# Moving the gather-index staging of the edge loops from the Vector engine to GpSimd

A Trainium2 kernel in raw Bass, reviewed for correctness before it was run.

## The reference

~~~python
import numpy as np
import jax
import jax.numpy as jnp
def _softmax(x, axis=-1):
    return jax.nn.softmax(x, axis=axis)
def _gelu(x):
    return jax.nn.gelu(x, approximate=True)
def _silu(x):
    return jax.nn.silu(x)
def _sigmoid(x):
    return jax.nn.sigmoid(x)
def _layernorm(x, axis=-1, eps=1e-05):
    m = jnp.mean(x, axis=axis, keepdims=True)
    v = jnp.var(x, axis=axis, keepdims=True)
    return (x - m) / jnp.sqrt(v + eps)
def _scatter_add(tgt, idx, src, axis=0):
    return tgt.at[idx].add(src)
def _segment_sum(src, seg, n):
    return jax.ops.segment_sum(src, seg, n)
kernel_name = 'mk_gnn_resnorm_d2_gnn_r8_67eeed'
def setup_inputs(seed: int=0):
    np.random.seed(seed)
    _w = jnp.asarray
    def _rec_inputs():
        import jax
        import jax.numpy as jnp
        _gk = jax.random.key(seed)
        x = -0.0009044 + 1 * jax.random.normal(jax.random.fold_in(_gk, 1), (12500, 16), jnp.float32)
        _s = jax.random.randint(jax.random.fold_in(_gk, 2), (200000,), 0, 12500, jnp.int32)
        _d = jax.random.randint(jax.random.fold_in(_gk, 3), (200000,), 0, 12500, jnp.int32)
        _loop = jnp.arange(12500, dtype=jnp.int32)
        src = jnp.concatenate([_s, _d, _loop])
        dst = jnp.concatenate([_d, _s, _loop])
        _o = jnp.argsort(dst, stable=True)
        src = src[_o]
        dst = dst[_o]
        edge_attr_8 = -0.00019784 + 0.999804 * jax.random.normal(jax.random.fold_in(_gk, 12), (412500, 8), jnp.float32)
        edge_weight = jax.random.uniform(jax.random.fold_in(_gk, 14), (412500,), jnp.float32, 0.0, 1)
        return (x, src, dst, edge_attr_8, edge_weight)
    x, src, dst, edge_attr_8, edge_weight = _rec_inputs()
    def _L0_gnn_setup():
        import jax, jax.numpy as jnp
        import numpy as np
        N_NODES = 12500
        N_EDGES = 400000
        F_IN = 16
        F_HID = 32
        def _gcn_conv(x, row, col, edge_w, W, b, num_nodes):
            loop = jnp.arange(num_nodes)
            r = jnp.concatenate([row, loop])
            c = jnp.concatenate([col, loop])
            ew = jnp.concatenate([edge_w, jnp.ones((num_nodes,), dtype=edge_w.dtype)])
            deg = jax.ops.segment_sum(ew, c, num_segments=num_nodes)
            dis = jnp.where(deg > 0, jax.lax.rsqrt(deg), 0.0)
            norm = dis[r] * ew * dis[c]
            xw = x @ W.T
            msg = xw[r] * norm[:, None]
            out = jax.ops.segment_sum(msg, c, num_segments=num_nodes)
            return out + b
        key = jax.random.key(seed)
        ks = jax.random.split(key, 8)
        x = jax.random.normal(ks[0], (N_NODES, F_IN), dtype=jnp.float32)
        edge_index = jax.random.randint(ks[1], (2, N_EDGES), 0, N_NODES, dtype=jnp.int64)
        edge_w = jax.random.uniform(ks[2], (N_EDGES,), dtype=jnp.float32)
        W1 = jax.random.normal(ks[3], (F_HID, F_IN), dtype=jnp.float32) * 0.1
        b1 = jax.random.normal(ks[4], (F_HID,), dtype=jnp.float32) * 0.1
        W2 = jax.random.normal(ks[5], (F_IN, F_HID), dtype=jnp.float32) * 0.1
        b2 = jax.random.normal(ks[6], (F_IN,), dtype=jnp.float32) * 0.1
        return {'x': x, 'edge_index': edge_index, 'edge_w': edge_w, 'W1': W1, 'b1': b1, 'W2': W2, 'b2': b2, 'num_nodes': N_NODES}
    _L0_gnn_all = _L0_gnn_setup()
    _L0_gnn_in = {k: v for k, v in _L0_gnn_all.items() if k in ('W1', 'b1', 'W2', 'b2')}
    del _L0_gnn_all
    def _L1_gnn_setup():
        import jax, jax.numpy as jnp
        import numpy as np
        N = 6250
        E = 100000
        S = 2
        D_NODE_IN, D_EDGE_IN, D, H, D_OUT = (16, 8, 64, 64, 16)
        LN_EPS = 1e-05
        def _mlp(x, w0, b0, w1, b1):
            return jax.nn.silu(x @ w0 + b0) @ w1 + b1
        def _ln(x, g, b):
            m = jnp.mean(x, axis=-1, keepdims=True)
            v = jnp.var(x, axis=-1, keepdims=True)
            return (x - m) * jax.lax.rsqrt(v + LN_EPS) * g + b
        key = jax.random.key(seed)
        ks = iter(jax.random.split(key, 40))
        p = lambda shape: jax.random.normal(next(ks), shape, dtype=jnp.float32) * 0.1
        inp = {'node_feat': jax.random.normal(next(ks), (N, D_NODE_IN), dtype=jnp.float32), 'edge_feat': jax.random.normal(next(ks), (E, D_EDGE_IN), dtype=jnp.float32), 'senders': jax.random.randint(next(ks), (E,), 0, N, dtype=jnp.int32), 'receivers': jax.random.randint(next(ks), (E,), 0, N, dtype=jnp.int32), 'node_enc_w0': p((D_NODE_IN, H)), 'node_enc_b0': p((H,)), 'node_enc_w1': p((H, D)), 'node_enc_b1': p((D,)), 'node_enc_g': jnp.ones((D,), jnp.float32), 'node_enc_beta': jnp.zeros((D,), jnp.float32), 'edge_enc_w0': p((D_EDGE_IN, H)), 'edge_enc_b0': p((H,)), 'edge_enc_w1': p((H, D)), 'edge_enc_b1': p((D,)), 'edge_enc_g': jnp.ones((D,), jnp.float32), 'edge_enc_beta': jnp.zeros((D,), jnp.float32), 'edge_blk_w0': p((S, 3 * D, H)), 'edge_blk_b0': p((S, H)), 'edge_blk_w1': p((S, H, D)), 'edge_blk_b1': p((S, D)), 'edge_blk_g': jnp.ones((S, D), jnp.float32), 'edge_blk_beta': jnp.zeros((S, D), jnp.float32), 'node_blk_w0': p((S, 2 * D, H)), 'node_blk_b0': p((S, H)), 'node_blk_w1': p((S, H, D)), 'node_blk_b1': p((S, D)), 'node_blk_g': jnp.ones((S, D), jnp.float32), 'node_blk_beta': jnp.zeros((S, D), jnp.float32), 'dec_w0': p((D, H)), 'dec_b0': p((H,)), 'dec_w1': p((H, D_OUT)), 'dec_b1': p((D_OUT,))}
        return inp
    _L1_gnn_all = _L1_gnn_setup()
    _L1_gnn_in = {k: v for k, v in _L1_gnn_all.items() if k in ('node_enc_w0', 'node_enc_b0', 'node_enc_w1', 'node_enc_b1', 'node_enc_g', 'node_enc_beta', 'edge_enc_w0', 'edge_enc_b0', 'edge_enc_w1', 'edge_enc_b1', 'edge_enc_g', 'edge_enc_beta', 'edge_blk_w0', 'edge_blk_b0', 'edge_blk_w1', 'edge_blk_b1', 'edge_blk_g', 'edge_blk_beta', 'node_blk_w0', 'node_blk_b0', 'node_blk_w1', 'node_blk_b1', 'node_blk_g', 'node_blk_beta', 'dec_w0', 'dec_b0', 'dec_w1', 'dec_b1')}
    del _L1_gnn_all
    return {'x': x, 'src': src, 'dst': dst, 'edge_attr_8': edge_attr_8, 'edge_weight': edge_weight, 'L0_gnn_W1': _L0_gnn_in['W1'], 'L0_gnn_b1': _L0_gnn_in['b1'], 'L0_gnn_W2': _L0_gnn_in['W2'], 'L0_gnn_b2': _L0_gnn_in['b2'], 'L1_gnn_node_enc_w0': _L1_gnn_in['node_enc_w0'], 'L1_gnn_node_enc_b0': _L1_gnn_in['node_enc_b0'], 'L1_gnn_node_enc_w1': _L1_gnn_in['node_enc_w1'], 'L1_gnn_node_enc_b1': _L1_gnn_in['node_enc_b1'], 'L1_gnn_node_enc_g': _L1_gnn_in['node_enc_g'], 'L1_gnn_node_enc_beta': _L1_gnn_in['node_enc_beta'], 'L1_gnn_edge_enc_w0': _L1_gnn_in['edge_enc_w0'], 'L1_gnn_edge_enc_b0': _L1_gnn_in['edge_enc_b0'], 'L1_gnn_edge_enc_w1': _L1_gnn_in['edge_enc_w1'], 'L1_gnn_edge_enc_b1': _L1_gnn_in['edge_enc_b1'], 'L1_gnn_edge_enc_g': _L1_gnn_in['edge_enc_g'], 'L1_gnn_edge_enc_beta': _L1_gnn_in['edge_enc_beta'], 'L1_gnn_edge_blk_w0': _L1_gnn_in['edge_blk_w0'], 'L1_gnn_edge_blk_b0': _L1_gnn_in['edge_blk_b0'], 'L1_gnn_edge_blk_w1': _L1_gnn_in['edge_blk_w1'], 'L1_gnn_edge_blk_b1': _L1_gnn_in['edge_blk_b1'], 'L1_gnn_edge_blk_g': _L1_gnn_in['edge_blk_g'], 'L1_gnn_edge_blk_beta': _L1_gnn_in['edge_blk_beta'], 'L1_gnn_node_blk_w0': _L1_gnn_in['node_blk_w0'], 'L1_gnn_node_blk_b0': _L1_gnn_in['node_blk_b0'], 'L1_gnn_node_blk_w1': _L1_gnn_in['node_blk_w1'], 'L1_gnn_node_blk_b1': _L1_gnn_in['node_blk_b1'], 'L1_gnn_node_blk_g': _L1_gnn_in['node_blk_g'], 'L1_gnn_node_blk_beta': _L1_gnn_in['node_blk_beta'], 'L1_gnn_dec_w0': _L1_gnn_in['dec_w0'], 'L1_gnn_dec_b0': _L1_gnn_in['dec_b0'], 'L1_gnn_dec_w1': _L1_gnn_in['dec_w1'], 'L1_gnn_dec_b1': _L1_gnn_in['dec_b1']}
def reference(x, src, dst, edge_attr_8, edge_weight, L0_gnn_W1, L0_gnn_b1, L0_gnn_W2, L0_gnn_b2, L1_gnn_node_enc_w0, L1_gnn_node_enc_b0, L1_gnn_node_enc_w1, L1_gnn_node_enc_b1, L1_gnn_node_enc_g, L1_gnn_node_enc_beta, L1_gnn_edge_enc_w0, L1_gnn_edge_enc_b0, L1_gnn_edge_enc_w1, L1_gnn_edge_enc_b1, L1_gnn_edge_enc_g, L1_gnn_edge_enc_beta, L1_gnn_edge_blk_w0, L1_gnn_edge_blk_b0, L1_gnn_edge_blk_w1, L1_gnn_edge_blk_b1, L1_gnn_edge_blk_g, L1_gnn_edge_blk_beta, L1_gnn_node_blk_w0, L1_gnn_node_blk_b0, L1_gnn_node_blk_w1, L1_gnn_node_blk_b1, L1_gnn_node_blk_g, L1_gnn_node_blk_beta, L1_gnn_dec_w0, L1_gnn_dec_b0, L1_gnn_dec_w1, L1_gnn_dec_b1):
    import jax
    import jax.numpy as jnp
    def _L0_gnn_ref(x, edge_index, edge_w, W1, b1, W2, b2, num_nodes):
        import jax, jax.numpy as jnp
        import numpy as np
        N_NODES = 12500
        N_EDGES = 400000
        F_IN = 16
        F_HID = 32
        def _gcn_conv(x, row, col, edge_w, W, b, num_nodes):
            loop = jnp.arange(num_nodes)
            r = jnp.concatenate([row, loop])
            c = jnp.concatenate([col, loop])
            ew = jnp.concatenate([edge_w, jnp.ones((num_nodes,), dtype=edge_w.dtype)])
            deg = jax.ops.segment_sum(ew, c, num_segments=num_nodes)
            dis = jnp.where(deg > 0, jax.lax.rsqrt(deg), 0.0)
            norm = dis[r] * ew * dis[c]
            xw = x @ W.T
            msg = xw[r] * norm[:, None]
            out = jax.ops.segment_sum(msg, c, num_segments=num_nodes)
            return out + b
        row, col = (edge_index[0], edge_index[1])
        h = _gcn_conv(x, row, col, edge_w, W1, b1, num_nodes)
        h = jax.nn.relu(h)
        out = _gcn_conv(h, row, col, edge_w, W2, b2, num_nodes)
        return out
    def _L1_gnn_ref(node_feat, edge_feat, senders, receivers, node_enc_w0, node_enc_b0, node_enc_w1, node_enc_b1, node_enc_g, node_enc_beta, edge_enc_w0, edge_enc_b0, edge_enc_w1, edge_enc_b1, edge_enc_g, edge_enc_beta, edge_blk_w0, edge_blk_b0, edge_blk_w1, edge_blk_b1, edge_blk_g, edge_blk_beta, node_blk_w0, node_blk_b0, node_blk_w1, node_blk_b1, node_blk_g, node_blk_beta, dec_w0, dec_b0, dec_w1, dec_b1):
        import jax, jax.numpy as jnp
        import numpy as np
        N = 6250
        E = 100000
        S = 2
        D_NODE_IN, D_EDGE_IN, D, H, D_OUT = (16, 8, 64, 64, 16)
        LN_EPS = 1e-05
        def _mlp(x, w0, b0, w1, b1):
            return jax.nn.silu(x @ w0 + b0) @ w1 + b1
        def _ln(x, g, b):
            m = jnp.mean(x, axis=-1, keepdims=True)
            v = jnp.var(x, axis=-1, keepdims=True)
            return (x - m) * jax.lax.rsqrt(v + LN_EPS) * g + b
        num_nodes = node_feat.shape[0]
        n = _ln(_mlp(node_feat, node_enc_w0, node_enc_b0, node_enc_w1, node_enc_b1), node_enc_g, node_enc_beta)
        e = _ln(_mlp(edge_feat, edge_enc_w0, edge_enc_b0, edge_enc_w1, edge_enc_b1), edge_enc_g, edge_enc_beta)
        for s in range(S):
            ce = jnp.concatenate([e, n[senders], n[receivers]], axis=-1)
            e = e + _ln(_mlp(ce, edge_blk_w0[s], edge_blk_b0[s], edge_blk_w1[s], edge_blk_b1[s]), edge_blk_g[s], edge_blk_beta[s])
            agg = jax.ops.segment_sum(e.astype(jnp.float32), receivers, num_segments=num_nodes)
            cn = jnp.concatenate([n, agg.astype(n.dtype)], axis=-1)
            n = n + _ln(_mlp(cn, node_blk_w0[s], node_blk_b0[s], node_blk_w1[s], node_blk_b1[s]), node_blk_g[s], node_blk_beta[s])
        return _mlp(n, dec_w0, dec_b0, dec_w1, dec_b1)
    edge_index = jnp.stack([src, dst])
    x = _layernorm(x + _L0_gnn_ref(x, edge_index, edge_weight, L0_gnn_W1, L0_gnn_b1, L0_gnn_W2, L0_gnn_b2, 12500), axis=-1)
    x = _layernorm(x + _L1_gnn_ref(x, edge_attr_8, src, dst, L1_gnn_node_enc_w0, L1_gnn_node_enc_b0, L1_gnn_node_enc_w1, L1_gnn_node_enc_b1, L1_gnn_node_enc_g, L1_gnn_node_enc_beta, L1_gnn_edge_enc_w0, L1_gnn_edge_enc_b0, L1_gnn_edge_enc_w1, L1_gnn_edge_enc_b1, L1_gnn_edge_enc_g, L1_gnn_edge_enc_beta, L1_gnn_edge_blk_w0, L1_gnn_edge_blk_b0, L1_gnn_edge_blk_w1, L1_gnn_edge_blk_b1, L1_gnn_edge_blk_g, L1_gnn_edge_blk_beta, L1_gnn_node_blk_w0, L1_gnn_node_blk_b0, L1_gnn_node_blk_w1, L1_gnn_node_blk_b1, L1_gnn_node_blk_g, L1_gnn_node_blk_beta, L1_gnn_dec_w0, L1_gnn_dec_b0, L1_gnn_dec_w1, L1_gnn_dec_b1), axis=-1)
    return x
_drawn_inputs = setup_inputs
def setup_inputs(seed=0):
    import zlib
    import numpy as np
    out = dict(_drawn_inputs(seed))
    spreads = {'L1_gnn_node_enc_g': (1.0, 0.2),
     'L1_gnn_node_enc_beta': (0.0, 0.1),
     'L1_gnn_edge_enc_g': (1.0, 0.2),
     'L1_gnn_edge_enc_beta': (0.0, 0.1),
     'L1_gnn_edge_blk_g': (1.0, 0.2),
     'L1_gnn_edge_blk_beta': (0.0, 0.1),
     'L1_gnn_node_blk_g': (1.0, 0.2),
     'L1_gnn_node_blk_beta': (0.0, 0.1)}
    factors = {'edge_weight': 8.0,
     'L0_gnn_W1': 7.766,
     'L1_gnn_node_blk_b0': 39.916,
     'L1_gnn_node_blk_b1': 27.2}
    for name, (base, spread) in spreads.items():
        noise = np.random.default_rng([zlib.crc32(name.encode()), seed]).standard_normal(out[name].shape)
        drawn = base * np.exp(spread * noise) if base else spread * noise
        out[name] = jnp.asarray(drawn.astype(out[name].dtype))
    for name, factor in factors.items():
        out[name] = (out[name] * factor).astype(out[name].dtype)
    return out
~~~

## The kernel before

This version passed the check below.

Parts that the change does not touch are left out, as marked.

~~~python
import itertools
import concourse.bass as bass
from concourse import mybir
from contextlib import ExitStack
F32, I32, BF16, F16 = mybir.dt.float32, mybir.dt.int32, mybir.dt.bfloat16, mybir.dt.float16
ACT = mybir.ActivationFunctionType
ALU = mybir.AluOpType
AX = mybir.AxisListType
N = 12500
E = 412500
C = 98
NP = 128 * C
G = 8
NIT = 404
NT = NIT * G
NIST = 403
NB = 26
NTP = 128 * NB
NTL = NT - (NB - 1) * 128
TABW = 258
EPS = 1e-5
MAGIC = 1597463007.0
XP = 3
GL, GN = 14, 7
ROUND = 12582912.0
SLOT_TILE = [(s // 2) + 4 * (s % 2) for s in range(G)]
TILE_SLOT = [SLOT_TILE.index(t) for t in range(G)]
# ... lines 28 to 32 left out
class Mark:
    def __init__(self, sem):
        self.sem, self.base = sem, 0
    def __call__(self, n):
        return self.sem, self.base + n
    def passed(self, n):
        self.base += n
def bc(ap, shape):
    return ap.to_broadcast(shape)
def build(nc, a, out):
    ctx = ExitStack()
    with ctx:
        def sbuf(c, name, shape, dt=F32):
            return c.enter_context(nc.sbuf_tensor(name, shape, dt))
        def dram(name, shape, dt=F32):
            return nc.dram_tensor(name, shape, dt, kind="Internal").ap()
        def mark(name):
            return Mark(ctx.enter_context(nc.semaphore(name)))
# ... lines 51 to 69 left out
        pair = [ctx.enter_context(nc.psum_tensor(f"pair{i}", [128, 1024], F32)) for i in range(3)]
        ps = [pair[i // 2][:, 512 * (i % 2):512 * (i % 2) + 512] for i in range(6)]
        psw = ctx.enter_context(nc.psum_tensor("psw", [128, 1024], F32))
# ... lines 73 to 114 left out
        NA = sbuf(ctx, "NA", [128, C, 128])
# ... lines 116 to 118 left out
        def lasts_ahead(F):
            E = {80: 16, 64: 20, 16: 24}[F]
# ... lines 121 to 142 left out
        def tables():
            with ExitStack() as c:
# ... lines 145 to 185 left out
                HIT, CUM, BEST, ROW, TI, GI, ZERO, CN, ES, CHAIN, CAR, TAB, SOLO = range(1, 14)
                P_HIST, P_OFF, P_ROW, P_COL = range(1, 5)
                G_IOTA, G_TRI = 6, 7
# ... lines 189 to 339 left out
        def weights():
            with ExitStack() as c:
# ... lines 342 to 344 left out
                DC = 7
# ... lines 346 to 364 left out
                SPLITS = [(e_b1[i], b1t[i], 64, 8) for i in range(3)] + [(n_b1[i], b1t[3 + i], 64, 8) for i in range(3)] + [
# ... lines 366 to 384 left out
                N_SP, N_ACT, N_ZERO = 6 * 3 + 2 * 8, 4 + 2 + 12 + 4 + 4 + 8 + 5 + 12 + 1, 8
                def sp(eng):
# ... lines 387 to 391 left out
                    eng.dma_start(ew[:, :], a["ew_s"]).then_inc(d_out.sem, 16)
                    eng.dma_start(srcT[:, :], a["src_s"]).then_inc(d_out.sem, 16)
                    eng.dma_start(dl_d.rearrange("(p n) -> p n", p=128), dlb.rearrange("p q e -> p (q e)")).then_inc(d_out.sem, 16)
                    for i in range(6):
# ... lines 396 to 457 left out
                def pool(eng):
                    eng.memset(blank[:, :], 0.0).then_inc(g_blank.sem, 1)
                    for n in range(C // DC):
# ... lines 461 to 463 left out
                        for q in range(DC):
                            eng.indirect_dma_start(
                                out=gd[k][:, q, :], out_offset=None, in_=tab_d,
                                in_offset=bass.IndirectOffsetOnAxis(ap=tidx[:, n * DC + q:n * DC + q + 1], axis=0)).then_inc(d_gd[k].sem, 16)
                def pe(eng):
                    eng.wait_ge(*d_w(16 * N_SP))
# ... lines 470 to 574 left out
        def drive(eng, step, tail):
            for j in range(19):
                step(j, j // 8, j % 8)
            with eng.Fori(2, (NIST - 3) // 8) as i:
                for b in range(3, 11):
                    step(i * 8 + b, i, b)
            for j in range(NIST, NIST + tail):
                step(j, j // 8, j % 8)
        def turns(k, d):
            return (NIST - k + d - 1) // d
        def stage(j, off):
            return not isinstance(j, int) or 0 <= j - off < NIST
        def done(eng, sem, j, off):
            v = j - (off - 1)
            if not isinstance(v, int) or v > 0:
                eng.wait_ge(sem.sem, v + sem.base)
        def landed(eng, sems, n, i, b, off):
            d = len(sems)
            gen = i * (8 // d) + (b - off) // d
            if not isinstance(gen, int) or gen >= 0:
                m = sems[(b - off) % d]
                eng.wait_ge(m.sem, (gen + 1) * (16 * n) + m.base)
        def halves(eng, m, j, off, n):
            v = (j - off) * 2 + n
            if not isinstance(v, int) or v > 0:
                eng.wait_ge(m.sem, v + m.base)
        def settle(eng, sem):
            eng.sem_inc(sem, 1)
        iow8 = bc(iow[:, :].rearrange("p (o e) -> p o e", o=1), [128, G, 128])
        def onehot(eng, P, columns, j):
            return eng.tensor_tensor(P[:, :, :], bc(columns.rearrange("p (o e) -> p o e", o=1), [128, G, 128]),
                                     bc(dlT[:, bass.ds(j * G, G)].rearrange("p (s o) -> p s o", o=1), [128, G, 128]),
                                     ALU.is_equal)
        L_BW, L_Z, L_PT, L_PRE = 2, 2, 3, 4
        v_p, p_seg, a_seg, a_h, p_pre, p_x, a_sq, v_ln, v_msg = [
            mark(f"e_{n}") for n in ("vp", "pseg", "aseg", "ah", "ppre", "px", "asq", "vln", "vmsg")]
        v_pt, p_rt, a_rt, v_sum, a_zr = [mark(f"e_{n}") for n in ("vpt", "prt", "art", "vsum", "azr")]
        p_u, v_red, v_tab = [mark(f"e_{n}") for n in ("pu", "vred", "vtab")]
        s_m = [ctx.enter_context(nc.semaphore(f"e_mark{b}")) for b in range(2)]
        v_ix, s_blank = mark("e_vix"), mark("e_blank")
        s_g, s_z, s_so, s_ro, s_dl = [[mark(f"e_{n}{b}") for b in range(m)]
                                      for n, m in (("g", 8), ("z", 8), ("so", 2), ("ro", 4), ("dl", 2))]
        def edge_loop(tag, FG, table, seg_d, mlp=None, attr=False, expand=False, zsrc=None, zw=None, zout=None, ew2=None, counted=None, held=None, xp=0):
            L_GA = 2 if expand else 3
            L_LN, L_SEG = (6, 8) if mlp else (5, 6)
            L_ST = L_SUM = L_SEG + 1
            AHEAD = 3 if expand else 8 - L_LN
            GA = G - xp
            near = held is not None
            FS = (64 if mlp else 0) + (FG if ew2 is not None else 0)
            FM = FS - FG if ew2 is not None else 64
            SP_ = 128 if FS == 80 else FS
            seg_rows = seg_d.rearrange("w t f -> w (t f)")
            with ExitStack() as c:
                def many(name, shape, dt=F32, n=2):
                    return [sbuf(c, f"{tag}_{name}{b}", shape, dt) for b in range(n)]
                def landings(name, n):
                    return [Mark(c.enter_context(nc.semaphore(f"{tag}_{name}{b}"))) for b in range(n)]
                columns = psw[:, 512:640] if expand else ps[4][:, 0:128]
                L_DONE = L_SUM + 1 if mlp and zout is not None and not attr else L_ST
                ix = many("ix", [128, G], I32, n=8)
                gt = many("gt", [128, G, FG], n=8)
                thin = near and not mlp
                P = many("P", [128, G, 128], BF16 if thin else F32)
                R = many("R", [128, G, FS])
                sg = many("sg", [128, G * FS])
                if mlp:
                    hT, sq = many("hT", [128, 512]), many("sq", [128, G, 64])
                    ss, vv, yy, tt, mq = [sbuf(c, f"{tag}_{n}", [128, G]) for n in ("ss", "vv", "yy", "tt", "mq")]
                    summed = zout is not None and not attr
                    DZ = 8 if summed else 4
                    s_zt = s_z[0:DZ]
                    zt = many("z", [16 if attr else 128, 512], n=DZ)
                if expand:
                    Pt, dl = many("Pt", [128, G * 128], BF16), many("dl", [128, 2 * G * 128], BF16)
                    Bw = many("Bw", [128, G, 192], BF16, n=4)
                    s_bw = landings("bw", 4)
                if held is not None:
                    Oh, dl = many("Oh", [128, GN, xp * 128], BF16), many("dl", [128, 2 * xp * 128], F16)
                    part = [sbuf(c, f"{tag}_part{k}", [128, GN, FG, GL], BF16) for k in range(3)]
# ... lines 655 to 657 left out
                    rest = sbuf(c, f"{tag}_rest", [128, G, FG])
                if zout is not None:
                    rT = many("rT", [128, 512], n=4)
                if attr:
# ... lines 662 to 664 left out
                def windows(eng, which, j, b, first):
                    k = (b - L_BW) % 4
                    done(eng, p_pre, j, L_BW + 4)
                    settle(eng, s_m[0])
                    _, at = nc.values_load_multi_w_load_instructions(
                        basei[0:1, bass.ds((j - L_BW) * G + first, 4)], engines=[which], min_val=0, max_val=N * 192,
                        skip_runtime_bounds_check_because="a tile's first dst is a node's number")
                    for t in range(4):
                        eng.dma_start(Bw[k][:, first + t, :], tb_f[bass.ds(at[t], 128 * 192)].rearrange("(p f) -> p f", f=192)
                                      ).then_inc(s_bw[k].sem, 16)
                def load_z(eng, j, b):
# ... lines 676 to 678 left out
                    else:
                        done(eng, p_pre, j, L_Z + DZ)
                    settle(eng, s_m[0])
                    src = a["attr_t"] if attr else zsrc
                    eng.dma_start(zt[k][:, :], src[bass.ds(j - L_Z, 1), :, :].rearrange("o p n -> p (o n)")).then_inc(s_z[k].sem, 16)
                def sp(eng):
                    if held is not None:
                        eng.dma_start(seg64_d[:, NT - 96:NT, :], bc(none_d.rearrange("w (o f) -> w o f", o=1), [128, 96, 64])
                                      ).then_inc(s_blank.sem, 16)
                    def step(j, i, b):
                        if stage(j, 0) and expand and b % 2 == 0:
                            h = (b // 2) % 2
                            done(eng, v_pt, j, 3)
                            settle(eng, s_m[0])
                            eng.dma_start(dl[h][:, :], dl_d[bass.ds(j * (G * 128), 2 * G * 128)].partition_broadcast(128)
                                          ).then_inc(s_dl[h].sem, 16)
                        if stage(j, 0) and held is not None and b % 2 == 0:
                            h = (b // 2) % 2
                            done(eng, v_pt, j, 3)
                            settle(eng, s_m[0])
                            eng.dma_start(dl[h][:, :].rearrange("p (o e) -> p o e", o=2),
                                          hp_d[bass.ds(j, 2), (XP - xp) * 128:].partition_broadcast(128)).then_inc(s_dl[h].sem, 16)
                        if stage(j, L_Z) and attr:
                            load_z(eng, j, b)
                        if stage(j, L_BW) and expand:
                            windows(eng, mybir.EngineType.SP, j, b, 0)
                    drive(eng, step, L_BW if expand or attr else 0)
                    if held is not None:
                        eng.wait_ge(*s_blank(16))
                def pool(eng):
                    def step(j, i, b):
                        if stage(j, L_GA):
                            k = (b - L_GA) % 8
                            done(eng, v_ix, j, L_GA)
                            if stage(j, L_GA + 1) and mlp:
                                landed(eng, s_g, GA, i, b, L_GA + 1)
                            settle(eng, s_m[1])
                            for s in range(GA):
                                eng.indirect_dma_start(out=gt[k][:, s, :], out_offset=None, in_=table[:, :],
                                                       in_offset=bass.IndirectOffsetOnAxis(ap=ix[k][:, s:s + 1], axis=0),
                                                       ).then_inc(s_g[k].sem, 16)
                    drive(eng, step, L_GA)
                    E, early = lasts_ahead(FS)
                    for k in range(2):
                        eng.wait_ge(*s_so[k](16 * (E * 128 // G // 2)))
                    for q in range(E):
                        eng.indirect_dma_start(
                            out=early[:, q, :], out_offset=None, in_=seg_d.rearrange("w t f -> (w t) f"),
                            in_offset=bass.IndirectOffsetOnAxis(ap=lidx[:, q:q + 1], axis=0)).then_inc(s_last[q // 4].sem, 16)
                def dve(eng):
                    eng.tensor_copy(columns, iow[:, :])
                    for k in range(AHEAD):
                        eng.tensor_copy(ix[k][:, :], srcT[:, k * G:k * G + G]).then_inc(v_ix.sem, 1)
                    eng.drain()
                    if counted == 0:
                        eng.tensor_tensor(NA[:, :, 64:128], bc(cnt[:, :].rearrange("p (c o) -> p c o", o=1), [128, C, 64]),
                                          bc(e_be[0][:, :].rearrange("p (o f) -> p o f", o=1), [128, C, 64]), ALU.mult)
                    elif counted is not None:
                        for k in range(C):
                            eng.scalar_tensor_tensor(out=NA[:, k, 64:128], in0=e_be[counted][:, :], scalar=cnt[:, k:k + 1],
                                                     in1=NA[:, k, 64:128], op0=ALU.mult, op1=ALU.add)
                    if held is not None:
                        table_parts(eng)
                    def chosen(j, k, k8):
                        done(eng, p_u, j, L_LN)
                        for t in range(xp):
                            last = eng.scalar_tensor_tensor(
                                out=own[:, t, :, :], in0=bc(iow[:, 0:GL].rearrange("p (f l) -> p f l", f=1), [128, FG, GL]),
                                scalar=colT[:, bass.ds((j - L_LN) * XP + XP - xp + t, 1)],
                                in1=near_out(k, t).rearrange("p (f l) -> p f l", l=GL), op0=ALU.is_equal, op1=ALU.mult)
                        last.then_inc(v_red.sem, 1)
                        eng.drain()
                        eng.reduce_sum(gt[k8][:, GA:G, :], own[:, :, :, :], axis=AX.X)
                        eng.drain()
                    def message_parts(eng, k):
                        eng.tensor_copy(Rp[k][:, :, 0, :], R[k][:, :, :])
                        eng.drain()
                        eng.tensor_tensor(rest[:, :, :], R[k][:, :, :], Rp[k][:, :, 0, :], ALU.subtract)
                        eng.drain()
                        eng.tensor_copy(Rp[k][:, :, 1, :], rest[:, :, :])
                        eng.drain()
                        return eng.tensor_tensor(Rp[k][:, :, 2, :], rest[:, :, :], Rp[k][:, :, 1, :], ALU.subtract)
                    def indices(j, b):
                        eng.tensor_copy(ix[(b + AHEAD) % 8][:, :], srcT[:, bass.ds((j + AHEAD) * G, G)]).then_inc(v_ix.sem, 1)
                    def step(j, i, b):
                        if expand and (stage(j, 0) or stage(j, L_PT)):
                            done(eng, p_pre, j, L_PT + 2)
                            if stage(j, 0):
                                indices(j, b)
                        if mlp and summed and stage(j, L_SUM):
                            k, kz = (b - L_SUM) % 4, (b - L_SUM) % DZ
                            done(eng, p_rt, j, L_SUM)
                            landed(eng, s_ro, 1, i, b, L_SUM + 4)
                            eng.scalar_tensor_tensor(out=rT[k][:, :], in0=ps[5][:, :], scalar=gct[1][:, 0:1], in1=zt[kz][:, :],
                                                     op0=ALU.mult, op1=ALU.add).then_inc(v_sum.sem, 1)
                        if stage(j, L_PT) and expand:
                            t = b - L_PT
                            h = (t // 2) % 2
                            eng.wait_ge(s_dl[h].sem, (i * 2 + t // 4 + 1) * 16 + s_dl[h].base)
                            eng.tensor_scalar(Pt[t % 2][:, :], dl[h][:, t % 2 * G * 128:(t % 2 + 1) * G * 128], iop[:, 0:1], None,
                                              ALU.is_equal).then_inc(v_pt.sem, 1)
                        if stage(j, L_PT) and held is not None:
                            t = b - L_PT
                            h = (t // 2) % 2
                            eng.wait_ge(s_dl[h].sem, (i * 2 + t // 4 + 1) * 16 + s_dl[h].base)
                            done(eng, p_u, j, L_PT + 2)
                            for g in range(GN):
                                last = eng.tensor_scalar(Oh[t % 2][:, g, :], dl[h][:, t % 2 * xp * 128:(t % 2 + 1) * xp * 128],
                                                         iog[:, g:g + 1], None, ALU.is_equal)
                            last.then_inc(v_pt.sem, 1)
                        if stage(j, L_LN):
                            k, k8 = (b - L_LN) % 2, (b - L_LN) % 8
                            if held is not None:
                                chosen(j, k, k8)
                            done(eng, p_seg, j, L_LN + 2)
                            if ew2 is not None:
                                landed(eng, s_g, GA, i, b, L_LN)
                                last = eng.tensor_tensor(R[k][:, :, FM:FS], gt[k8][:, :, :],
                                                         bc(ew2[:, bass.ds((j - L_LN) * G, G)].rearrange("p (s o) -> p s o", o=1),
                                                            [128, G, FG]), ALU.mult)
                                if thin:
                                    eng.drain()
                                    last = message_parts(eng, k)
                                last.then_inc(v_msg.sem, 1)
                        if stage(j, 0) and ew2 is not None:
                            indices(j, b)
                        if stage(j, L_LN):
                            k = (b - L_LN) % 2
                            onehot(eng, P[k], columns, j - L_LN).then_inc(v_p.sem, 1)
                            if mlp:
                                done(eng, a_sq, j, L_LN)
                                eng.reduce_sum(ss[:, :], sq[k][:, :, :], axis=AX.X)
                                eng.drain()
                                eng.tensor_scalar(vv[:, :], ss[:, :], 1.0 / 64, EPS, ALU.mult, ALU.add)
                                eng.drain()
                                newton(eng, yy[:, :], vv[:, :], tt[:, :], mq[:, :])
                                eng.drain()
                                if zout is not None:
                                    done(eng, p_rt, j, L_LN + 2)
                                eng.tensor_tensor(R[k][:, :, 0:64], ps[2 + k][:, :].rearrange("p (s f) -> p s f", s=G),
                                                  bc(yy[:, :].rearrange("p (s o) -> p s o", o=1), [128, G, 64]),
                                                  ALU.mult).then_inc(v_ln.sem, 1)
                    drive(eng, step, L_SUM if mlp and summed else L_LN)
                def table_parts(eng):
                    x = held.rearrange("p (g l) f -> p g f l", l=GL)
# ... lines 824 to 833 left out
                def act(eng):
                    warm(eng)
                    def step(j, i, b):
                        if stage(j, L_SEG) and attr:
                            done(eng, v_ln, j, L_SEG)
                            done(eng, p_rt, j, L_SEG + 1)
                            eng.activation(zr[:, :, :], R[(b - L_SEG) % 2][:, :, 0:64], ACT.Copy).then_inc(a_zr.sem, 1)
                        if stage(j, L_LN) and mlp:
                            k = (b - L_LN) % 2
                            done(eng, p_x, j, L_LN)
                            done(eng, v_ln, j, L_LN + 2)
                            eng.activation(sq[k][:, :, :].rearrange("p s f -> p (s f)"), ps[2 + k][:, :],
                                           ACT.Square).then_inc(a_sq.sem, 1)
                        if stage(j, L_PRE) and mlp:
                            k = (b - L_PRE) % 2
                            done(eng, p_pre, j, L_PRE)
                            done(eng, p_x, j, L_PRE + 2)
                            if attr:
                                eng.activation(hT[k][:, :], ps[k][:, :], ACT.Silu, bias=e_b0[:, 0:1]).then_inc(a_h.sem, 1)
                            else:
                                eng.activation(hT[k][:, :], ps[k][:, :], ACT.Silu).then_inc(a_h.sem, 1)
                        if stage(j, L_SEG):
                            k = (b - L_SEG) % 2
                            done(eng, p_seg, j, L_SEG)
                            landed(eng, s_so, 1, i, b, L_SEG + 2)
                            eng.activation(sg[k][:, :].rearrange("p (t f) -> p t f", t=G),
                                           psw[:, 0:G * SP_].rearrange("p (t f) -> p t f", t=G)[:, :, 0:FS],
                                           ACT.Copy).then_inc(a_seg.sem, 1)
                            if attr:
                                done(eng, p_rt, j, L_SEG)
                                landed(eng, s_ro, 1, i, b, L_SEG + 4)
                                eng.activation(rT[(b - L_SEG) % 4][:, :], ps[5][:, :], ACT.Copy, scale=gct[0][:, 0:1]).then_inc(a_rt.sem, 1)
                        if stage(j, L_Z) and mlp and not attr:
                            load_z(eng, j, b)
                        if stage(j, L_BW) and expand:
                            windows(eng, mybir.EngineType.Activation, j, b, 4)
                        if stage(j, L_ST):
                            k = (b - L_ST) % 2
                            done(eng, a_seg, j, L_ST)
                            settle(eng, s_m[0])
                            eng.dma_start(seg_rows[:, bass.ds((j - L_ST) * (G * FS), G * FS)], sg[k][:, :]).then_inc(s_so[k].sem, 16)
                        if stage(j, L_DONE) and zout is not None:
                            k = (b - L_DONE) % 4
# ... lines 877 to 888 left out
                def pe(eng):
                    if held is not None:
                        eng.wait_ge(*v_tab(1))
                    def fetch(j, b):
# ... lines 893 to 895 left out
                        for t in range(xp):
                            for g in range(GN):
                                for n in range(3):
                                    last = eng.matmul(near_out(k, t), Oh[k][:, g, 128 * t:128 * t + 128],
                                                      part[n][:, g, :, :].rearrange("p f l -> p (f l)"),
                                                      start=g == 0 and n == 0 and t % 2 == 0, stop=g == GN - 1 and n == 2,
                                                      skip_group_check=True)
                        last.then_inc(p_u.sem, 1)
                    def step(j, i, b):
                        if stage(j, L_PRE) and held is not None:
                            fetch(j, b)
                        if stage(j, L_LN) and mlp:
                            k = (b - L_LN) % 2
                            done(eng, a_h, j, L_LN)
                            done(eng, v_ln, j, L_LN + 2)
                            for q in range(4):
                                eng.matmul(ps[2 + k][:, 128 * q:128 * q + 128], hT[k][:, 128 * q:128 * q + 128],
                                           mlp[0][:, :], start=q == 0, stop=False, skip_group_check=True)
                            eng.matmul(ps[2 + k][:, :], ones67[32 * mlp[1]:32 * mlp[1] + 3, :], e_b1[mlp[1]], start=False, stop=True,
                                       skip_group_check=True).then_inc(p_x.sem, 1)
                        if stage(j, L_PRE) and mlp:
                            k = (b - L_PRE) % 2
                            done(eng, a_h, j, L_PRE + 2)
                            if expand:
                                landed(eng, s_g, G, i, b, L_PRE)
                                rows = gt[(b - L_PRE) % 8][:, :, :].rearrange("p s f -> p (s f)")
                                for q in range(4):
                                    eng.matmul(ps[k][:, 128 * q:128 * q + 128], rows[:, 128 * q:128 * q + 128],
                                               ident[:, :], start=q == 0, stop=False, is_transpose=True, skip_group_check=True)
                                landed(eng, s_bw, G, i, b, L_PRE)
                                done(eng, v_pt, j, L_PRE)
                                for q, n, h in itertools.product(range(4), range(3), range(2)):
                                    t = SLOT_TILE[2 * q + h]
                                    eng.matmul(ps[k][64 * h:64 * h + 64, 128 * q:128 * q + 128], Bw[(b - L_PRE) % 4][:, t, 64 * n:64 * n + 64],
                                               Pt[k][:, 128 * t:128 * t + 128], start=False, stop=False, skip_group_check=True)
                            landed(eng, s_zt, 1, i, b, L_PRE)
                            eng.matmul(ps[k][:, :], (e_w0 if attr else zw)[:, :], zt[(b - L_PRE) % DZ][:, :],
                                       start=not expand, stop=True, skip_group_check=True).then_inc(p_pre.sem, 1)
                        if stage(j, L_SEG):
                            k = (b - L_SEG) % 2
                            done(eng, v_p, j, L_SEG)
                            if mlp:
                                done(eng, v_ln, j, L_SEG)
                            if ew2 is not None:
                                done(eng, v_msg, j, L_SEG)
                            done(eng, a_seg, j, L_SEG + 1)
                            for s in range(G):
                                t = SLOT_TILE[s]
                                for n in range(3 if thin else 1):
                                    last = eng.matmul(psw[:, SP_ * t:SP_ * t + FS], P[k][:, s, :], Rp[k][:, s, n, :] if thin else R[k][:, s, :],
                                                      start=n == 0, stop=n == 2 or not thin)
                            last.then_inc(p_seg.sem, 1)
                            if zout is not None:
                                if summed:
                                    done(eng, v_sum, j, L_SEG + 1)
                                else:
                                    done(eng, a_rt, j, L_SEG + 1)
                                if attr:
                                    done(eng, a_zr, j, L_SEG)
                                flat = (zr if attr else R[k])[:, :, :].rearrange("p s f -> p (s f)")
                                for q in range(4):
                                    last = eng.matmul(ps[5][:, 128 * q:128 * q + 128], flat[:, 128 * q:128 * q + 128], ident[:, :],
                                                      start=q == 0, stop=q == 3, is_transpose=True, skip_group_check=True)
                                last.then_inc(p_rt.sem, 1)
                    drive(eng, step, L_SEG)
                progs = {"gpsimd": pool, "vector": dve, "scalar": act, "tensor": pe}
                if mlp or held is not None:
                    progs["sync"] = sp
                in_block(nc, progs)
                for m in (v_p, p_seg, a_seg):
                    m.passed(NIST)
                v_ix.passed(NIST + AHEAD)
                for m in (a_h, p_pre, p_x, a_sq, v_ln) if mlp else ():
                    m.passed(NIST)
                if expand or near:
                    v_pt.passed(NIST)
                for k in range(8):
                    s_g[k].passed(16 * GA * turns(k, 8))
                for k in range(DZ if mlp else 0):
                    s_z[k].passed(16 * turns(k, DZ))
                for k in range(2):
                    s_so[k].passed(16 * turns(k, 2))
                    if expand or near:
                        s_dl[k].passed(16 * ((NIT // 2 - k + 1) // 2))
                for k in range(4 if zout is not None else 0):
                    s_ro[k].passed(16 * turns(k, 4))
                if attr:
                    p_rt.passed(NIST)
                    a_rt.passed(NIST)
                if mlp and summed:
                    p_rt.passed(NIST)
                    v_sum.passed(NIST)
                if ew2 is not None:
                    v_msg.passed(NIST)
                if near:
                    v_tab.passed(1)
                    for m in (p_u, v_red):
                        m.passed(NIST)
        GROUPS = [(g, min(8, C - g)) for g in range(0, C, 8)]
        N_PART = 5
        LASTS = [(q, min(4, NB - q)) for q in range(0, NB, 4)]
        s_solo, s_first, s_part = [mark(f"s_{n}") for n in ("solo", "first", "part")]
        s_last = [mark(f"s_last{n}") for n in range(len(LASTS))]
        s_sum = [mark(f"s_sum{n}") for n in range(len(GROUPS))]
        p_lt, v_lt, v_scan, p_lb, v_lb = [mark(n) for n in ("p_lt", "v_lt", "v_scan", "p_lb", "v_lb")]
        class Sums:
            def __init__(self, c, tag, seg_d, FS, agg, room, runs, turned=None):
# ... lines 1003 to 1006 left out
                self.first = sbuf(c, f"{tag}_first", [128, NB, FS])
                self.LT = sbuf(c, f"{tag}_LT", [FS, NB * 128])[:, :] if turned is None else turned[0:FS, :]
                self.run = runs[0:FS, 0:NT]
                self.solo = room[0:FS, 0:NT]
            def tiles(self, q, n):
                return self.seg_d[0, q * 128:(q + n) * 128, :].rearrange("(q p) f -> p q f", p=128)
            def sp(self, eng):
                Q = NB - 1
# ... lines 1015 to 1028 left out
            def pool_last(self, eng):
                for q in range(self.E, NB):
                    eng.indirect_dma_start(
                        out=self.last(q), out_offset=None, in_=self.rows,
                        in_offset=bass.IndirectOffsetOnAxis(ap=lidx[:, q:q + 1], axis=0)).then_inc(s_last[q // 4].sem, 16)
            def pool_sums(self, eng):
                eng.wait_ge(*s_part(16 * N_PART))
                for n, (g, m) in enumerate(GROUPS):
                    for k in range(g, g + m):
                        eng.indirect_dma_start(
                            out=self.agg[:, k, :], out_offset=None, in_=self.rows,
                            in_offset=bass.IndirectOffsetOnAxis(ap=gidx[:, k:k + 1], axis=0)).then_inc(s_sum[n].sem, 16)
            def pe(self, eng):
                FS = self.FS
# ... lines 1043 to 1057 left out
            def dve(self, eng):
                FS = self.FS
# ... lines 1060 to 1068 left out
                for n, (g, m) in enumerate(LASTS):
# ... lines 1070 to 1075 left out
                    last.then_inc(v_lb.sem, 1)
            def passed(self):
                n = len(LASTS)
                for m, v in ((s_solo, 16), (s_first, 32), (s_part, 16 * N_PART), (v_scan, 1), (p_lt, n), (v_lt, n), (p_lb, n), (v_lb, n)):
# ... lines 1080 to 1115 left out
        def conv1():
            with ExitStack() as c:
# ... lines 1118 to 1125 left out
                ORDER, BEHIND = (2, 3, 0, 1), (0, 0, 1, 1)
# ... lines 1127 to 1205 left out
        def node_phase(tag, seg_d, w0, b0, stage_i, edges=None, nxt=None):
            with ExitStack() as c:
                enc, dec = edges is None, nxt is None
                FS = 16 if enc else 64
# ... lines 1210 to 1216 left out
                AB = two("AB", [128, 8, 128]) if not dec else None
                TB = [sbuf(c, f"{tag}_TB{b}", [128, 8, 192], BF16) for b in range(2)] if not dec else None
# ... lines 1219 to 1227 left out
                ORDER, BEHIND = (6, 2, 3, 4, 7, 5, 0, 1, 8), (0, 0, 1, 1, 2, 2, 3, 3, 3)
# ... lines 1229 to 1251 left out
                def pe(eng):
                    sums.pe(eng)
                    def go(s, n):
                        k, (g, m) = n % 2, GROUPS[n]
                        W = 64 * m
# ... lines 1257 to 1270 left out
                        if s == 2:
                            eng.wait_ge(*n_x(n + 1))
                            need(eng, n_hid, n)
                            if enc:
                                for i in range(m // 2):
                                    K = min(64, 16 * m)
# ... lines 1277 to 1320 left out
                def act(eng):
                    warm(eng)
                    def go(s, n):
                        k, (g, m) = n % 2, GROUPS[n]
                        W = 64 * m
# ... lines 1326 to 1464 left out
def kernel(**inputs):
# ... lines 1466 to 1500 left out
    for n, x in arr.items():
        x = _np.ascontiguousarray(x)
        arrays[f"in_{n}"] = x
        args[n] = nc.dram_tensor(f"in_{n}", x.shape, _mybir.dt.from_np(x.dtype), kind="ExternalInput").ap()
    out = nc.dram_tensor("out_0", (N, 16), _mybir.dt.float32, kind="ExternalOutput").ap()
# ... lines 1506 to 1509 left out
~~~

## The change

The edge loops gather node rows with indirect DMAs whose index columns are staged from `srcT` into eight rotating `ix` buffers. This change takes the staging copies off the busy Vector engine and has GpSimd make them itself, one column after each gather it issues, for the next tile. A GpSimd-owned semaphore `g_ix` replaces `v_ix`. GpSimd now waits directly on the consumer of the gathered rows (`p_pre` or `v_msg`) before reusing a `gt` buffer, and no longer waits for the previous tile's gathers to land.

~~~diff
--- before.py
+++ after.py
@@ -610,16 +610,15 @@
             mark(f"e_{n}") for n in ("vp", "pseg", "aseg", "ah", "ppre", "px", "asq", "vln", "vmsg")]
         v_pt, p_rt, a_rt, v_sum, a_zr = [mark(f"e_{n}") for n in ("vpt", "prt", "art", "vsum", "azr")]
         p_u, v_red, v_tab = [mark(f"e_{n}") for n in ("pu", "vred", "vtab")]
         s_m = [ctx.enter_context(nc.semaphore(f"e_mark{b}")) for b in range(2)]
-        v_ix, s_blank = mark("e_vix"), mark("e_blank")
+        g_ix, s_blank = mark("e_gix"), mark("e_blank")
         s_g, s_z, s_so, s_ro, s_dl = [[mark(f"e_{n}{b}") for b in range(m)]
                                       for n, m in (("g", 8), ("z", 8), ("so", 2), ("ro", 4), ("dl", 2))]
         def edge_loop(tag, FG, table, seg_d, mlp=None, attr=False, expand=False, zsrc=None, zw=None, zout=None, ew2=None, counted=None, held=None, xp=0):
             L_GA = 2 if expand else 3
             L_LN, L_SEG = (6, 8) if mlp else (5, 6)
             L_ST = L_SUM = L_SEG + 1
-            AHEAD = 3 if expand else 8 - L_LN
             GA = G - xp
             near = held is not None
             FS = (64 if mlp else 0) + (FG if ew2 is not None else 0)
             FM = FS - FG if ew2 is not None else 64
@@ -708,16 +707,21 @@
                 def pool(eng):
                     def step(j, i, b):
                         if stage(j, L_GA):
                             k = (b - L_GA) % 8
-                            done(eng, v_ix, j, L_GA)
-                            if stage(j, L_GA + 1) and mlp:
-                                landed(eng, s_g, GA, i, b, L_GA + 1)
+                            if expand:
+                                done(eng, p_pre, j, L_GA + 8)
+                            else:
+                                done(eng, v_msg, j, L_GA + 8)
+                            done(eng, g_ix, j, L_GA)
                             settle(eng, s_m[1])
                             for s in range(GA):
                                 eng.indirect_dma_start(out=gt[k][:, s, :], out_offset=None, in_=table[:, :],
                                                        in_offset=bass.IndirectOffsetOnAxis(ap=ix[k][:, s:s + 1], axis=0),
                                                        ).then_inc(s_g[k].sem, 16)
+                                last = eng.tensor_copy(ix[(k + 1) % 8][:, s:s + 1], srcT[:, bass.ds((j - L_GA + 1) * G + s, 1)])
+                            last.then_inc(g_ix.sem, 1)
+                    eng.tensor_copy(ix[0][:, 0:GA], srcT[:, 0:GA]).then_inc(g_ix.sem, 1)
                     drive(eng, step, L_GA)
                     E, early = lasts_ahead(FS)
                     for k in range(2):
                         eng.wait_ge(*s_so[k](16 * (E * 128 // G // 2)))
@@ -726,10 +730,8 @@
                             out=early[:, q, :], out_offset=None, in_=seg_d.rearrange("w t f -> (w t) f"),
                             in_offset=bass.IndirectOffsetOnAxis(ap=lidx[:, q:q + 1], axis=0)).then_inc(s_last[q // 4].sem, 16)
                 def dve(eng):
                     eng.tensor_copy(columns, iow[:, :])
-                    for k in range(AHEAD):
-                        eng.tensor_copy(ix[k][:, :], srcT[:, k * G:k * G + G]).then_inc(v_ix.sem, 1)
                     eng.drain()
                     if counted == 0:
                         eng.tensor_tensor(NA[:, :, 64:128], bc(cnt[:, :].rearrange("p (c o) -> p c o", o=1), [128, C, 64]),
                                           bc(e_be[0][:, :].rearrange("p (o f) -> p o f", o=1), [128, C, 64]), ALU.mult)
@@ -757,15 +759,9 @@
                         eng.drain()
                         eng.tensor_copy(Rp[k][:, :, 1, :], rest[:, :, :])
                         eng.drain()
                         return eng.tensor_tensor(Rp[k][:, :, 2, :], rest[:, :, :], Rp[k][:, :, 1, :], ALU.subtract)
-                    def indices(j, b):
-                        eng.tensor_copy(ix[(b + AHEAD) % 8][:, :], srcT[:, bass.ds((j + AHEAD) * G, G)]).then_inc(v_ix.sem, 1)
                     def step(j, i, b):
-                        if expand and (stage(j, 0) or stage(j, L_PT)):
-                            done(eng, p_pre, j, L_PT + 2)
-                            if stage(j, 0):
-                                indices(j, b)
                         if mlp and summed and stage(j, L_SUM):
                             k, kz = (b - L_SUM) % 4, (b - L_SUM) % DZ
                             done(eng, p_rt, j, L_SUM)
                             landed(eng, s_ro, 1, i, b, L_SUM + 4)
@@ -773,8 +769,9 @@
                                                      op0=ALU.mult, op1=ALU.add).then_inc(v_sum.sem, 1)
                         if stage(j, L_PT) and expand:
                             t = b - L_PT
                             h = (t // 2) % 2
+                            done(eng, p_pre, j, L_PT + 2)
                             eng.wait_ge(s_dl[h].sem, (i * 2 + t // 4 + 1) * 16 + s_dl[h].base)
                             eng.tensor_scalar(Pt[t % 2][:, :], dl[h][:, t % 2 * G * 128:(t % 2 + 1) * G * 128], iop[:, 0:1], None,
                                               ALU.is_equal).then_inc(v_pt.sem, 1)
                         if stage(j, L_PT) and held is not None:
@@ -799,10 +796,8 @@
                                 if thin:
                                     eng.drain()
                                     last = message_parts(eng, k)
                                 last.then_inc(v_msg.sem, 1)
-                        if stage(j, 0) and ew2 is not None:
-                            indices(j, b)
                         if stage(j, L_LN):
                             k = (b - L_LN) % 2
                             onehot(eng, P[k], columns, j - L_LN).then_inc(v_p.sem, 1)
                             if mlp:
@@ -963,9 +958,9 @@
                     progs["sync"] = sp
                 in_block(nc, progs)
                 for m in (v_p, p_seg, a_seg):
                     m.passed(NIST)
-                v_ix.passed(NIST + AHEAD)
+                g_ix.passed(NIST + 1)
                 for m in (a_h, p_pre, p_x, a_sq, v_ln) if mlp else ():
                     m.passed(NIST)
                 if expand or near:
                     v_pt.passed(NIST)
~~~

## The check

The check is the build for the chip, then a run in the instruction-level simulator with its race detector on. The run must end, and the outputs must be finite and agree with the reference within bounds. The ways it can end:

A. it passes
B. a data race: two accesses to the same memory (SBUF, PSUM or DRAM) that nothing orders, a PSUM bank conflict among them
C. a semaphore race: a wait that different increments can meet, or an increment or clear that is not ordered with a wait and can change what the wait sees
D. deadlock or hang: instructions wait on each other for ever, whether the build finds the cycle, the simulator stops, or the run times out
E. NaN or inf turns up in an output or on the way
F. wrong values: finite, but they differ from the reference by more than the check allows
G. a read of memory that was never written or still holds another tile's data, or an access out of bounds
H. the build refuses the kernel: no space, an operand or instruction that the hardware rules do not allow, or a check of the builder such as low-precision accumulation
I. the chip stops the program with an error

## The review, before the run

Let m = j - L_GA be the tile that GpSimd gathers in a step.

**`g_ix` counts.** The prologue copy into `ix[0]` gives 1 and each of the 403 steps gives 1, so 404 in all, which matches `g_ix.passed(NIST + 1)`. `done(eng, g_ix, j, L_GA)` waits for base + m + 1, which is the prologue plus m steps. Only the last column's copy increments, but GpSimd completes in order on each core, so the count covers all columns. The read of `ix[m%8]` is ordered after its writes, with a real semaphore on the same engine.

**`gt` reuse.** Previously `v_ix` carried this order, because the index copy followed the consumer. Now `done(eng, p_pre, j, L_GA + 8)` waits for m - 7, so tiles 0..m-8 have been read by the PE. The `v_msg` wait gives the same bound in the loops without `expand`. The old occupant of `gt[m%8]` is tile m-8, so this is exact. `v_msg` exists in every loop without `expand`, since the old code staged indices there only under `ew2 is not None`.

**`s_g` generations.** New increments on `s_g[k]` start only after the consumer of tile m-8 has passed its `landed` wait. Safe.

**`Pt` reuse.** `done(eng, p_pre, j, L_PT + 2)` moved into the `L_PT` block and still precedes the write of `Pt[t % 2]`. The summed block that now runs ahead of it is ordered by `p_rt` and `s_ro`.

**Bounds.** The last copy reads column (402 + 1)·8 + 7 = 3231, below NT = 3232. The old code read further. In the held loop only GA = 5 columns are copied, and only those are used.

**Deadlock.** GpSimd waits for progress on tile m-8, whose gathers it has already issued. No cycle.

**Outstanding gathers.** Without the `landed` wait up to 64 gathers can be queued. `pool_sums` already issues 98 without a wait between them.

**`ix` reuse: least trusted.** Step m gathers from `ix[k]` and writes the next tile's columns with `eng.tensor_copy(ix[(k + 1) % 8][:, s:s + 1], ...)`. That buffer last held the indices of tile m+1-8 = m-7. The step's wait proves completion only up to tile m-8, one tile short.

With numbers, in the expand loop at m = 7, j = 9: `done(eng, p_pre, j, 10)` has v = 0 and emits no wait at all. The step then writes `ix[0]`, the index operand of tile 0's gathers. GpSimd has waited on nothing that shows those gathers finished. At m = 8 the wait is `p_pre` >= 1, which covers tile 0, while the copy overwrites `ix[1]`, which belongs to tile 1. The same holds with `v_msg` in the other loops.

The old code was exact here. In expand it waited `p_pre` >= j-4 (tiles up to j-5) and wrote tile j+3 over tile j-5. In the other loops it copied after the `landed` wait on the very tile whose buffer it replaced. The deleted `landed(eng, s_g, GA, i, b, L_GA + 1)` would also have covered tile m-7 in the MLP loops.

What remains is the step's `g_ix` wait on GpSimd. If the index read counts as part of issuing the gather, the step's `g_ix` wait covers it, since the copy it counts comes after tile m-7's gathers on GpSimd. If it belongs to the asynchronous DMA until its semaphore fires, the copy and the read are unordered, and the detector should report it even though the timing makes wrong values unlikely. The Trainium skill's DMA page says that what a kernel author has for ordering is the completion semaphore. `L_GA + 7` in the two new waits would close this.

**Build and numerics.** A [128,1] int32 copy with a register offset is an ordinary GpSimd instruction. Indices stay below 2^24. The arithmetic is unchanged.

Chances: A 33, B 57, C 2, D 2, E 0, F 2, G 1, H 3, I 0.

Forecast: B

## The result

The version failed with a data race.

~~~text
RaceCondition: Single-core race (core 0)
WRITE(g1_ix0) without proper synchronization with prior op READ(g1_ix0) that updates e_g0 to 16, but this WRITE only waited on e_g0 >= 0.
Prior Instruction I-1137 :  PL DMACopy out=[dt.float32@g1_gt0_set:[[128, 128], [1, 16]]] in=[dt.float32@xs_d_set:[[16, 12544], [1, 16]], dt.int32@g1_ix0_set:[[8, 128], [1, 1]], R[Pool_last_index_1135]] queue=qPoolDynamic mode=Copy oob_is_err=True cce_op=AluOpType.bypass single_packet=False ant_dge_precooked=False  update:S[e_g0]+=16
Current Instruction I-1376 :  PL TensorCopy out=[dt.int32@g1_ix0_set:[[8, 128], [1, 1]]] in=[dt.int32@srcT_set+64:[[3296, 128], [1, 1]]] 
~~~

## The repair

A later version passed the same check. Against the failing version:

~~~diff
--- before.py
+++ after.py
@@ -707,18 +707,19 @@
                 def pool(eng):
                     def step(j, i, b):
                         if stage(j, L_GA):
                             k = (b - L_GA) % 8
                             if expand:
                                 done(eng, p_pre, j, L_GA + 8)
                             else:
                                 done(eng, v_msg, j, L_GA + 8)
                             done(eng, g_ix, j, L_GA)
+                            landed(eng, s_g, GA, i, b, L_GA + 7)
                             settle(eng, s_m[1])
                             for s in range(GA):
                                 eng.indirect_dma_start(out=gt[k][:, s, :], out_offset=None, in_=table[:, :],
                                                        in_offset=bass.IndirectOffsetOnAxis(ap=ix[k][:, s:s + 1], axis=0),
                                                        ).then_inc(s_g[k].sem, 16)
                                 last = eng.tensor_copy(ix[(k + 1) % 8][:, s:s + 1], srcT[:, bass.ds((j - L_GA + 1) * G + s, 1)])
                             last.then_inc(g_ix.sem, 1)
                     eng.tensor_copy(ix[0][:, 0:GA], srcT[:, 0:GA]).then_inc(g_ix.sem, 1)
                     drive(eng, step, L_GA)
~~~

## Why

**The fault.** GpSimd rotates eight `ix` buffers. While it issues tile m's gathers from `ix[k]`, it writes the next tile's columns with this line:

`last = eng.tensor_copy(ix[(k + 1) % 8][:, s:s + 1], srcT[:, bass.ds((j - L_GA + 1) * G + s, 1)])`

Buffer `(k + 1) % 8` last served tile m-7. The two new waits, `done(eng, p_pre, j, L_GA + 8)` and `done(eng, v_msg, j, L_GA + 8)`, reach only to tile m-8. That is right for `gt[k]`, whose old occupant is tile m-8, and one tile short for `ix`.

**The message.** The current instruction reads `srcT_set+64` and writes column 0 of `g1_ix0`. Column 64 equals (m + 1)·8 + s with s = 0, so m = 7. The gathered rows are 16 wide, so FG is 16. The `expand` path slices its rows as four blocks of 128 over eight slots, which needs 64. So `g1` runs without `expand`, L_GA is 3 and the step is j = 10, one of the 19 unrolled steps.

There `done(eng, v_msg, j, 11)` computes v = 10 - 10 = 0 and emits no wait. The prior instruction raises `e_g0` from 0 to 16 and writes the start of `g1_gt0`, so it is tile 0's gather for s = 0, issued at j = 3. GpSimd had waited for nothing that proves this gather finished, hence `only waited on e_g0 >= 0`. The `g_ix` wait orders the staging copies, and they carry no completion of a gather.

**Why the earlier version was clean.** In the loops without `expand` DVE ran `landed(eng, s_g, GA, i, b, L_LN)` and then copied tile j + AHEAD over tile j - L_LN, the tile that had just landed, since AHEAD was 8 - L_LN. With `expand`, it waited for `p_pre` up to tile j-5 and wrote over exactly that tile. The deleted `landed(eng, s_g, GA, i, b, L_GA + 1)` applied only under `mlp`, and there it had covered tile m-7 on GpSimd as well; the printed parts do not show whether `g1` runs with `mlp`.

**The repair.** One line is added: `landed(eng, s_g, GA, i, b, L_GA + 7)`. At j = 10, i = 1 and b = 2, so gen = 1 + (2 - 10)//8 = 0 and the semaphore is `s_g[0]`. The wait is for 16·GA, that is, all of tile 0's gathers.

At j = 9, gen is -1 and nothing is waited for, which is correct because `ix[7]` has no earlier occupant. In the loop, with L_GA = 3, b = 10 gives generation i and b = 3..9 gives i - 1, always tile m-7. The line stands ahead of the step's copies, so it covers all their columns. It is a true ordering on DMA completion, so it cures the overlap and does not merely quiet the checker.

It cannot wait on itself, since tile m-7's gathers were issued seven steps earlier on the same engine. The `p_pre` and `v_msg` waits remain necessary, because landing does not prove that the consumer has read `gt`. Writing `L_GA + 7` in those two waits instead would also reach tile m-7, because their producers wait for the gathers first; not run.

**Not settled.** The message reports one finding. That later tiles and the other edge loops have the same gap follows from the code, and no message shows it. No run shows whether values would have been wrong.

## On a chip

Nothing shown proves harm. By the Trainium skill's GPSIMD page a pair of Q7 cores generates the descriptors, and an instruction completes only when all eight cores have finished; with the `g_ix` wait of every step, that makes it likely that tile 0's indices were consumed long before the copy seven steps later. This is an inference: no page states when an indirect DMA has finished reading its index column, so the missing order is a real gap even if the chip would probably not show it.

## The review in hindsight

The forecast was B, and the review named the right buffer and distance: "That buffer last held the indices of tile m+1-8 = m-7. The step's wait proves completion only up to tile m-8, one tile short." Keeping two distances apart decided it, eight for `gt[k]` and seven for `ix[(k + 1) % 8]`, although a single consumer wait stood ahead of both.

The worked example at m = 7 found v = 0 and no consumer wait, which is the reported situation. It used the `expand` loop, j = 9, while the tool reported `g1`, which runs without `expand`, at j = 10. The review covered that in "The same holds with `v_msg` in the other loops."

It left open whether the index read ends at issue or at the DMA's semaphore. The message answers that for this checker: the read of `g1_ix0` is tied to the update of `e_g0`. The proposed fix differs from the one that passed and is not run.

## What to carry to other kernels

When the staging of a rotating buffer moves to another engine, compute the reuse distance of each buffer separately: at the same rotation depth, a wait that is exact for the buffer used now is one tile short for the buffer filled one tile ahead. An indirect DMA reads its index column as well as its table, and this checker holds that read open until the DMA's completion semaphore, even against a later instruction of the issuing engine. Before deleting a wait on landing, or moving a copy that stood behind one, list every buffer whose reuse it ordered and find the line that now does so.
